# A change to a kernel

A Trainium2 kernel in raw Bass. Each change is traced through the code before it is run; then its result is given, and at the end why.

## The inputs

From the reference program:

~~~python
kernel_name = 'mk_xattn_ffn_d1_seqx_r8_09ea27'
~~~

The reference program's inputs, by name, type and shape:

~~~text
x: float32 [16, 64, 256]
ctx_2048: float32 [16, 64, 256]
L0_xattn_w: float32 [256]
L0_xattn_u: float32 [256]
L0_ffn_gate_w: float32 [256, 32]
L0_ffn_w_gate: float32 [32, 256, 96]
L0_ffn_w_up: float32 [32, 256, 96]
L0_ffn_w_down: float32 [32, 96, 256]
~~~

## The kernel

This version passes the check below. Parts that the changes do not touch are left out, as marked.

~~~python
from contextlib import ExitStack
import concourse.bass as bass
from concourse import mybir
F32 = mybir.dt.float32
F32R = mybir.dt.float32r
BF16 = mybir.dt.bfloat16
ALU = mybir.AluOpType
ACT = mybir.ActivationFunctionType
AX = mybir.AxisListType
P = 128
TOP = 8
EPS = 1e-5
LIMIT = 60.0
class Chain:
    def __init__(self, engine, sem):
        self.engine, self.sem, self.count, self.turn = engine, sem, 0, None
    def add(self, instruction):
        self.count += 1
        instruction.then_inc(self.sem, 1)
        return self.count if self.turn is None else self.turn * self.per_turn + self.count
    def wait(self, value):
        self.engine.wait_ge(self.sem, value)
    def link(self, instruction):
        self.wait(self.add(instruction))
# ... lines 25 to 30 left out
class Unit:
    def __init__(self, n, tile, tiles, slot, norms, capped, by_log=False):
        self.n, self.tile, self.tiles, self.slot = n, tile, tiles, slot
        self.first_norm, self.second_norm = norms or (None, None)
        self.capped = capped
# ... lines 36 to 38 left out
def program(nc, x, ctx_in, decay, bonus, gate_w, w_gate, w_up, w_down, out):
    NB, S, C = x.shape
    E, _, INTER = w_gate.shape
    T = NB * S
    TILES = T // P
    HALF = T // 2
    HT = TILES // 2
    KT = C // P
    BPT = P // S
    NT = 2
    CAP = 2 * (T * TOP // E)
    FT = E * INTER // P
    EG = 4
    GT = EG * INTER // P
    GF = EG * INTER
    QI = P // EG
    GROUPS = E // EG
    assert GT * P == GF and GT * QI == INTER and CAP >= HALF and KT == 2 and GROUPS % 2 == 0
    PART = KT * GF
    assert PART == GT * C
    xt = x.rearrange("b s c -> (b s) c").rearrange("(n p) c -> p n c", p=P)
    ct = ctx_in.rearrange("b s c -> (b s) c").rearrange("(n p) c -> p n c", p=P)
# ... lines 61 to 63 left out
    wd_dram = w_down.rearrange("e (j q) c -> e q j c", q=QI)
    with ExitStack() as stack:
        def sb(name, shape, dt=F32):
            return stack.enter_context(nc.sbuf_tensor(name, shape, dt))
        def sem(name):
            return stack.enter_context(nc.semaphore(name))
        ident = sb("ident", [P, P])
        ident_bf = sb("ident_bf", [P, P], BF16)
# ... lines 72 to 79 stand in the diff
        bonus_sb = sb("bonus_sb", [P, KT])
        near = sb("near", [P, KT])
        shrink = sb("shrink", [P, KT])
        shift = sb("shift", [P, KT])
        gain = sb("gain", [P, KT])
        factors = [sb(f"factors{i}", [P, n * BPT * KT, S]) for i, n in enumerate((NT, 1))]
        gate_sb = sb("gate_sb", [P, KT, E])
        gate_hi = sb("gate_hi", [P, KT, E], F32R)
        gate_lo = sb("gate_lo", [P, KT, E], F32R)
        x_sb = sb("x_sb", [P, TILES, C])
        ctx_sb = sb("ctx_sb", [P, HT, C])
        ctx_tile = sb("ctx_tile", [P, 1, C])
# ... lines 92 to 98 stand in the diff
        def norm_sets(name, shape):
            return [sb(f"{name}{i}", shape(n)) for i, n in enumerate((NT, NT, 1, 1))]
        PAIRS = BPT * KT
        stats, mv = norm_sets("stats", lambda n: [P, n, 6]), norm_sets("mv", lambda n: [P, n, 2])
        var, rstd = norm_sets("var", lambda n: [P, n]), norm_sets("rstd", lambda n: [P, n])
        neg_mean, offset = norm_sets("neg_mean", lambda n: [P, n]), norm_sets("offset", lambda n: [P, n])
        normed = norm_sets("normed", lambda n: [P, n, C])
        keys = sets("keys", lambda n: [P, n * PAIRS, S])
        state = sets("state", lambda n: [P, 2, n * PAIRS, S])
# ... lines 108 to 151 stand in the diff
        ctx_landed, tile_landed = [sem(f"ctx_landed{i}") for i in range(2)], sem("tile_landed")
        small_landed, gate_landed = sem("small_landed"), sem("gate_landed")
# ... lines 154 to 160 stand in the diff
        var_ready, rstd_ready = sem("var_ready"), sem("rstd_ready")
        k_normed, k_turned, v_turned = sem("k_normed"), sem("k_turned"), sem("v_turned")
        weights_ready, keys_ready, den_ready, inv_ready = sem("weights_ready"), sem("keys_ready"), sem("den_ready"), sem("inv_ready")
# ... lines 164 to 173 stand in the diff
        LATER = HT
        def later(n):
            return Unit(n, n + 2, 1, 2, (n * 2, n * 2 + 1), True)
        early = Unit(2, HT, 1, 2, (2, 5), True, by_log=True)
        first_routed = [Unit(n, NT * n, NT, n, None, False) for n in range(2)]
        early_routed = Unit(2, HT, 1, 2, None, True)
        def later_routed(n):
            return Unit(n, n + 2, 1, 2, None, True)
        ROUTED = 2 + LATER
        TURNS = GROUPS // 2
        STEPS = GROUPS * GT
        TURN_STEPS = 2 * GT
        def raw_parts(slot, part):
            r = raw[slot][:, part, :]
            if part < 2:
                return r.rearrange("p (n j q) -> p j n q", j=GT, q=QI)
            return r
        def split_view(w, slot, part):
            v = w[slot][:, part, :]
            if part < 2:
                return v.rearrange("p (j n q) -> p j n q", j=GT, q=QI)
            return v
        def up_weight(w, slot, part, k, j):
            at = (j * KT + k) * P
            return w[slot][:, part, at:at + P]
        def down_weight(w, slot, j):
            return w[slot][:, 2, j * C:(j + 1) * C]
        block = stack.enter_context(nc.Block())
        @block.sync
        def _(sp):
            sp.dma_start(x_sb[:, 0:1, :], xt[:, 0:1, :]).then_inc(x_landed[0], 16)
# ... lines 205 to 237 stand in the diff
                sp.dma_start(ot[:, tiles, :], x1[:, tiles, :]).then_inc(out_stored, 16)
            sp.wait_ge(out_stored, 64)
        @block.gpsimd
        def _(pool):
            pool.sem_inc(t_lo_ready, 1)
# ... lines 243 to 249 stand in the diff
            pool.affine_select(out=ident[:], in_=ident[:], compare_op=ALU.not_equal, fill=1.0, base=0,
                               pattern=[[-1, P]], channel_multiplier=1).then_inc(consts_ready, 1)
            pool.affine_select(out=ident_bf[:], in_=ident_bf[:], compare_op=ALU.not_equal, fill=1.0, base=0,
# ... lines 253 to 261 stand in the diff
                if not isinstance(group, int) or group >= 2:
                    pool.wait_ge(down_done, (group - 1) * GT + 2)
                pool.tensor_tensor(split_view(wlo, slot, part), raw_parts(slot, part),
                                   split_view(whi, slot, part).bitcast(F32), ALU.subtract).then_inc(w_lo_ready, 1)
            pool.wait_ge(consts_ready, 2)
            def power(u, norm):
                pool.wait_ge(var_ready, norm + 1)
                row = u.norm_slot(norm)
                chain.link(pool.tensor_tensor(rstd[row][:], var[row][:], neg_half[:, 0:u.tiles], ALU.pow))
                pool.tensor_tensor(offset[row][:], neg_mean[row][:], rstd[row][:], ALU.mult).then_inc(rstd_ready, 1)
            def keep_low(u):
                pool.wait_ge(h_lo_ready, u.n + 1)
                pool.tensor_copy(h_lo[:, :, bass.ds(u.tile * P, P)], tile_lo[:].bitcast(F32)).then_inc(h_lo_kept, 1)
            for u in (*first_units, early):
                power(u, u.first_norm)
            for part in range(3):
                split_low(0, part, 0)
            for u in first_units:
                power(u, u.second_norm)
            def product_low(n, k):
                pool.wait_ge(t_hi_ready, n + 2)
                pool.wait_ge(down_done, n + 1)
                pool.tensor_tensor(t_lo[k % 2][:], t_sb[:], t_hi[k % 2][:].bitcast(F32), ALU.subtract).then_inc(t_lo_ready, 1)
            def turn(half, it, front, back, final=False):
                for k in range(TURN_STEPS):
                    if not final or k < TURN_STEPS - 1:
                        product_low(it * TURN_STEPS + (half * STEPS + k), k)
# ... lines 289 to 292 left out
                    ahead = k // GT + 1
                    if ahead == 1 or not final:
                        split_low(ahead % 2, k % GT, it * 2 + (half * GROUPS + ahead))
# ... lines 296 to 298 left out
            with pool.Fori(0, TURNS - 2) as again:
                chain.enter(again, 2)
                turn(0, again + 1, later(again + 4), later(again + 3))
            chain.leave(TURNS - 2)
            turn(0, TURNS - 1, None, later(TURNS + 1))
            with pool.Fori(0, TURNS - 1) as it:
                turn(1, it, None, None)
            turn(1, TURNS - 1, None, None, final=True)
        @block.scalar
        def _(act):
            act.dma_start(x_sb[:, 1:NT, :], xt[:, 1:NT, :]).then_inc(x_landed[0], 16)
            act.dma_start(decay_sb[:], decay.rearrange("(p k) -> p k", k=KT)).then_inc(small_landed, 16)
            act.dma_start(bonus_sb[:], bonus.rearrange("(p k) -> p k", k=KT)).then_inc(small_landed, 16)
            act.dma_start(ctx_sb[:, 0:NT, :], ct[:, 0:NT, :]).then_inc(ctx_landed[0], 16)
# ... lines 313 to 315 left out
            chain = Chain(act, act_chain)
            def decay_factors(n, table):
                act.wait_ge(small_landed, 32)
                act.wait_ge(zeroed, 1)
                for k in range(KT):
                    rows = table[:, k * n * BPT:(k + 1) * n * BPT, 1:]
                    nc.scalar.activation(rows, rows, ACT.Exp, bias=decay_sb[:, k:k + 1]).then_inc(factors_ready, 1)
# ... lines 323 to 325 left out
            def exps(u):
                act.wait_ge(k_turned if u.slot < 2 else v_turned, u.n + 1)
                per = u.tiles * BPT
                for to in (keys[u.slot], den_ps[u.slot]):
                    for k in range(KT):
                        rows = slice(k * per, (k + 1) * per)
                        last = nc.scalar.activation(to[:, rows, :], den_ps[u.slot][:, rows, :], ACT.Exp, bias=shift[:, k:k + 1])
                    if to is keys[u.slot]:
                        last.then_inc(weights_ready, 1)
                last.then_inc(keys_ready, 1)
            def norm_apply(u, src, ready, norm):
                act.wait_ge(rstd_ready, norm + 1)
                row = u.norm_slot(norm)
                for t in range(u.tiles):
                    tile = u.tile + t
                    last = nc.scalar.activation(normed[row][:, t, :], src[:, bass.ds(tile, 1), :] if u.slot == 2 else src[:, tile, :],
                                                ACT.Identity, bias=offset[row][:, t:t + 1], scale=rstd[row][:, t:t + 1])
                last.then_inc(ready, 1)
            def norm_x(u):
                act.wait_ge(x_landed[u.slot], 32 if u.slot == 0 else 16)
                norm_apply(u, x_sb, k_normed, u.first_norm)
            def norm_h(u):
                norm_apply(u, x1, h_normed, u.second_norm)
            def invert(u):
# ... lines 350 to 358 stand in the diff
                fr = h_ps[u.slot][:, 0:KT * cols].rearrange("p (k t) -> p k t", k=KT)
                if u.slot < 2:
                    at = u.tile * P
                    nc.scalar.activation(h_hi[:, :, at:at + cols], fr, ACT.Copy).then_inc(h_hi_ready, 1)
                else:
                    nc.scalar.activation(tile_hi[:], fr, ACT.Copy).then_inc(h_hi_ready, 1)
                    act.wait_ge(h_hi_ready, u.n + 1)
                    nc.scalar.activation(h_hi[:, :, bass.ds(u.tile * P, P)], tile_hi[:].bitcast(F32), ACT.Copy)
            def route_exps(u):
                act.wait_ge(max_ready, u.n + 1)
                for t in range(u.tiles):
                    at = wts[u.slot][:, t, :]
# ... lines 371 to 379 stand in the diff
                nc.scalar.activation(table_out[:], table_in[:], ACT.Silu).then_inc(silu_fetched, 1)
            def split_high(slot, part, group):
                act.wait_ge(raw_landed[slot], group * 40 + (80 - slot * 40))
                if not isinstance(group, int) or group >= 2:
                    act.wait_ge(down_done, (group - 1) * GT + 2)
                nc.scalar.activation(split_view(whi, slot, part), raw_parts(slot, part), ACT.Copy).then_inc(w_hi_ready, 1)
            nc.scalar.preload_act_table_set("natural_log_exp_and_others")
            norm_x(first_units[0])
            decay_factors(NT, factors[0])
# ... lines 389 to 393 left out
            decay_factors(1, factors[1])
            act.wait_ge(gate_landed, 16)
            nc.scalar.activation(gate_hi[:], gate_sb[:], ACT.Copy).then_inc(gate_hi_ready, 1)
            invert(first_units[0])
            exps(early)
            for part in range(2):
# ... lines 400 to 406 stand in the diff
                take_h(u)
            invert(early)
            for u in first_routed:
                route_exps(u)
# ... lines 411 to 417 stand in the diff
                act.wait_ge(down_done, n + 1)
                nc.scalar.activation(t_hi[k % 2][:], t_sb[:], ACT.Copy).then_inc(t_hi_ready, 1)
            def turn(half, it, front, back, routed, before=None, first_turn=False, final=False):
                def first_step():
                    if first_turn:
                        for u in first_routed:
                            take_route(u)
                    elif before:
# ... lines 426 to 430 left out
                def all_exps():
                    if front:
                        exps(front)
                    route_exps(routed)
                    fetch_silu(it * 2)
                beside = {0: first_step, 1: norms, 2: lambda: take_h(back), 3: all_exps}
                if not front:
                    beside[5] = lambda: take_route(routed)
                if half == 0 and not first_turn:
                    fetch_silu(it * 2 - 1)
                for k in range(TURN_STEPS):
                    step(it * TURN_STEPS + (half * STEPS + k), k, beside.get(k) if half == 0 else None)
                    ahead = k // GT + 1
                    if ahead == 1 or not final:
                        split_high(ahead % 2, k % GT, it * 2 + (half * GROUPS + ahead))
            turn(0, 0, later(3), early, early_routed, first_turn=True)
            with act.Fori(1, TURNS - 1) as it:
                turn(0, it, later(it + 3), later(it + 2), later_routed(it + 2), later_routed(it + 1))
            turn(0, TURNS - 1, None, later(TURNS + 1), later_routed(TURNS + 1), later_routed(TURNS))
            with act.Fori(0, TURNS - 1) as it:
                turn(1, it, None, None, None)
            turn(1, TURNS - 1, None, None, None, final=True)
        @block.tensor
        def _(pe):
            def turn_kv(u):
                if u is first_units[0]:
                    pe.wait_ge(consts_ready, 1)
# ... lines 458 to 460 left out
                else:
                    pe.wait_ge(tile_landed, (u.n - 1) * 16)
                    if u is not early:
                        pe.wait_ge(h_normed, u.n)
                    context = ctx_tile[:]
                for to, src, turned in ((k_ps[u.slot], normed[u.slot][:], k_turned), (v_ps[u.slot], context, v_turned)):
                    if turned is v_turned and u.slot < 2:
                        pe.wait_ge(ctx_landed[u.slot], 16)
                    for t in range(u.tiles):
                        rows = src[:, t, :].rearrange("p (c k) -> p k c", k=KT)
                        for k in range(KT):
                            at = (k * u.tiles + t) * P
                            last = nc.tensor.transpose(to[:, at:at + P], rows[:, k, :], ident[:])
                    last.then_inc(turned, 1)
            def turn_mixed(u):
                pe.wait_ge(mixed_ready, u.n + 1)
                for t in range(u.tiles):
                    for k in range(KT):
                        at = (t * KT + k) * P
                        last = nc.tensor.transpose(mixed_ps[u.slot][:, at:at + P],
                                                   mixed[u.slot][:, (k * u.tiles + t) * P:(k * u.tiles + t + 1) * P], ident[:])
                last.then_inc(mixed_turned, 1)
            def turn_h(u):
                pe.wait_ge(h_normed, u.n + 1)
                if u.slot == 2:
                    pe.wait_ge(route_ready, u.n)
                    if u is early:
                        pe.wait_ge(counted, 1)
                for t in range(u.tiles):
                    rows = normed[u.norm_slot(u.second_norm)][:, t, :].rearrange("p (c k) -> p k c", k=KT)
                    for k in range(KT):
                        at = (k * u.tiles + t) * P
                        last = nc.tensor.transpose(h_ps[u.slot][:, at:at + P], rows[:, k, :], ident[:])
                last.then_inc(h_turned, 1)
            def logits(u):
                if u is first_routed[0]:
# ... lines 497 to 499 left out
                for t in range(u.tiles):
                    if u.slot < 2:
                        cols = slice((u.tile + t) * P, (u.tile + t + 1) * P)
                        hi, lo = h_hi[:, :, cols], h_lo[:, :, cols]
# ... lines 504 to 506 left out
                    for n, (a, b, k) in enumerate(terms):
                        last = nc.tensor.matmul(logits_ps[u.slot][:, t * E:(t + 1) * E], a[:, k, :], b[:, k, :],
                                                start=(n == 0), stop=(n == len(terms) - 1))
                last.then_inc(logits_ready, 1)
            def first_counts():
                pe.wait_ge(mask_ready, 2)
                pe.wait_ge(consts_ready, 2)
                chosen = [mask[slot][:, t, :] for slot in range(2) for t in range(NT)]
                for n, m in enumerate(chosen):
                    last = nc.tensor.matmul(first_counts_ps, ones_bf[:], m, start=(n == 0), stop=(n == len(chosen) - 1))
                last.then_inc(ranks_ready, 1)
            def ranks(u):
# ... lines 519 to 537 stand in the diff
                terms = [(w, h, k) for k in range(KT) for w, h in ((whi, h_hi), (whi, h_lo), (wlo, h_hi))]
                for i, (w, h, k) in enumerate(terms):
# ... lines 540 to 549 stand in the diff
                    pe.wait_ge(w_lo_ready, group * 3 + 3)
                pe.wait_ge(t_hi_ready, n + 2)
                def product(t, a, b, stop=False):
                    return nc.tensor.matmul(y_tile(t), a[odd][:, t * P:(t + 1) * P], down_weight(b, slot, j), start=False, stop=stop)
                for t in range(HT):
                    product(t, t_hi, whi)
                    product(t, t_hi, wlo)
                pe.wait_ge(t_lo_ready, n + 2)
                for t in range(HT):
                    last = product(t, t_lo, whi, last_step and t % NT == NT - 1)
                    if last_step and t == NT - 1:
                        last.then_inc(y_ready, 1)
                last.then_inc(down_done, 1)
            def keep_clock(count):
                for i in range(count):
                    nc.tensor.matmul(bank[7][:], zeros_bf[:, 0:P], zeros_bf[:], start=(i == 0), stop=(i == count - 1))
            def start_sums():
                for m in range(KT):
                    nc.tensor.matmul(y_ps[m][:], zeros_bf[:, 0:P], zeros_bf[:], start=True, stop=False)
            def turn(half, it, front, back, routed, first_turn=False, last_turn=False):
                for k in range(TURN_STEPS):
# ... lines 571 to 587 stand in the diff
                        project(n + 1, 1, 0, 0, 0, GROUPS)
                    if back and k == 1:
                        turn_h(back)
                    if front and k == 1:
                        turn_kv(front)
                    if back and k == 2:
                        logits(routed)
                    if front and k == 5:
                        turn_mixed(front)
                    if k > 0:
                        down(n - 1, (k - 1) // GT, (k - 1) % GT, (k - 1) % 2, it * 2 + (half * GROUPS + (k - 1) // GT))
                    elif not first_turn:
                        down(n - 1, 1, GT - 1, 1, None)
# ... lines 601 to 611 stand in the diff
            for u in (*first_units, early):
                turn_kv(u)
            pe.wait_ge(inv_ready, 1)
            keep_clock(7)
            turn_mixed(first_units[0])
            turn_mixed(first_units[1])
            keep_clock(12)
            turn_h(first_units[0])
            turn_h(first_units[1])
            logits(first_routed[0])
            logits(first_routed[1])
            project(0, 0, 0, 0, 0, 0)
# ... lines 624 to 630 stand in the diff
            with pe.Fori(1, TURNS - 1) as it:
                turn(0, it, later(it + 3), later(it + 2), later_routed(it + 2))
            turn(0, TURNS - 1, None, later(TURNS + 1), later_routed(TURNS + 1), last_turn=True)
            down(STEPS - 1, 1, GT - 1, 1, None, last_step=True)
            turn(1, 0, None, None, None, first_turn=True)
            with pe.Fori(1, TURNS - 1) as it:
                turn(1, it, None, None, None)
            turn(1, TURNS - 1, None, None, None, last_turn=True)
            down(2 * STEPS - 1, 1, GT - 1, 1, None, last_step=True)
        @block.vector
        def _(dve):
            dve.sem_inc(t1_ready, 1)
            dve.sem_inc(t_ready, 1)
            chain = Chain(dve, dve_chain)
            link = chain.link
# ... lines 646 to 648 left out
            link(nc.vector.memset(table_in[:], 0.0))
            def settle():
                dve.sem_inc(settled, 1)
            def link_settled(instruction):
                chain.link(instruction)
                settle()
            def norm_stats(src, *units):
                rows = [u.norm_slot(u.first_norm if src is x_sb else u.second_norm) for u in units]
                for u, row in zip(units, rows):
# ... lines 658 to 660 left out
                for u, row in zip(units, rows):
                    for t in range(u.tiles):
                        last = nc.vector.bn_aggr(mv[row][:, t, :], stats[row][:, t, :])
                link(last)
                for u, row in zip(units, rows):
                    nc.vector.tensor_scalar(neg_mean[row][:], mv[row][:, :, 0], -1.0, None, ALU.mult)
                    nc.vector.tensor_scalar(var[row][:], mv[row][:, :, 1], EPS, None, ALU.add).then_inc(var_ready, 1)
# ... lines 668 to 670 left out
            def bonus_parts():
                dve.wait_ge(small_landed, 32)
                nc.vector.tensor_scalar(near[:], bonus_sb[:], LIMIT, -LIMIT, ALU.min, ALU.max)
                link(nc.vector.tensor_scalar(shrink[:], bonus_sb[:], -1.0, 0.0, ALU.mult, ALU.min))
# ... lines 675 to 679 left out
            def sums(u):
# ... lines 681 to 684 left out
                link(nc.vector.tensor_scalar(by_row(mixed[s])[:, :, 0:1], p[:, :, 0:1], -1.0 if u.by_log else 1.0, None, ALU.mult))
                dve.wait_ge(weights_ready, u.n + 1)
                weighed = chain.add(nc.vector.tensor_tensor(p, keys[s][:], p, ALU.mult))
                dve.wait_ge(keys_ready, u.n + 1)
                dve.wait_ge(factors_ready, KT if s < 2 else 2 * KT + 1)
                q_done = chain.add(nc.vector.tensor_tensor_scan(flat(state[s][:, 1]), flat(by_decay), flat(q), 0.0, ALU.mult, ALU.add))
                chain.wait(weighed)
                p_done = chain.add(nc.vector.tensor_tensor_scan(flat(state[s][:, 0]), flat(by_decay), flat(p), 0.0, ALU.mult, ALU.add))
                return q_done, p_done
            def fractions(u, q_done, p_done):
# ... lines 695 to 698 left out
                for now, before, done in (den, num) if s < 2 else (num, den):
                    chain.wait(done)
                    for k in range(KT):
                        rows = slice(k * per, (k + 1) * per)
                        last = nc.vector.scalar_tensor_tensor(out=now[:, rows, 1:], in0=now[:, rows, 1:], scalar=gain[:, k:k + 1],
                                                              in1=before[:, rows, 0:S - 1], op0=ALU.mult, op1=ALU.add)
                    if u.by_log and done is q_done:
                        last.then_inc(den_ready, 1)
                    else:
                        latest = chain.add(last)
                return latest
            def invert(u, done):
                chain.wait(done)
                link(nc.vector.reciprocal(inv[u.slot][:], den_ps[u.slot]))
# ... lines 713 to 719 left out
            def mix(u):
                s = u.slot
                inverse = inv[s][:]
                if u.by_log:
                    dve.wait_ge(inv_ready, u.n + 1)
                    link(nc.vector.tensor_tensor(den_ps[s], den_ps[s], inverse, ALU.mult))
                    link(nc.vector.scalar_tensor_tensor(out=inverse, in0=den_ps[s], scalar=2.0, in1=inverse,
                                                        op0=ALU.subtract, op1=ALU.mult))
                nc.vector.tensor_tensor(by_row(mixed[s])[:, :, 1:], num_ps[s][:, :, 1:], inverse[:, :, 1:],
                                        ALU.mult).then_inc(mixed_ready, 1)
            def add_mixed(*units):
                for u in units:
                    dve.wait_ge(mixed_turned, u.n + 1)
                    for t in range(u.tiles):
                        y = mixed_ps[u.slot][:, t * C:(t + 1) * C].rearrange("p (k c) -> p c k", k=KT)
                        last = nc.vector.tensor_tensor(x1[:, u.tile + t, :].rearrange("p (c k) -> p c k", k=KT),
                                                       x_sb[:, u.tile + t, :].rearrange("p (c k) -> p c k", k=KT), y,
                                                       ALU.subtract if u.by_log else ALU.add)
                link_settled(last)
                norm_stats(x1, *units)
            def h_low(u):
                dve.wait_ge(h_hi_ready, u.n + 1)
                cols = slice(u.tile * P, (u.tile + u.tiles) * P) if u.slot < 2 else None
                fr = h_ps[u.slot][:, 0:KT * u.tiles * P].rearrange("p (k t) -> p k t", k=KT)
                hi, lo = (h_hi[:, :, cols], h_lo[:, :, cols]) if u.slot < 2 else (tile_hi[:], tile_lo[:])
                nc.vector.tensor_tensor(lo, fr, hi.bitcast(F32), ALU.subtract).then_inc(h_lo_ready, 1)
            def largest(u):
                dve.wait_ge(logits_ready, u.n + 1)
                n = slice(0, u.tiles)
                nc.vector.tensor_reduce(neg_max[u.slot][:, n], wts[u.slot], AX.X, ALU.max, negate=True).then_inc(max_ready, 1)
            def choose(u):
                dve.wait_ge(expd_ready, u.n + 1)
                settle()
                n = slice(0, u.tiles)
                for t in range(u.tiles):
                    last = nc.vector.max(top[u.slot][:, t, :], wts[u.slot][:, t, :])
                link_settled(last)
                for t in range(u.tiles):
                    nc.vector.match_replace(out=replaced[u.slot][:, t, :], in_to_replace=top[u.slot][:, t, :],
                                            in_values=wts[u.slot][:, t, :], imm_value=-1.0)
# ... lines 760 to 784 stand in the diff
            for u in first_units:
                stats_x(u)
            bonus_parts()
            recur(first_units[0])
            stats_x(early)
            recur(first_units[1])
# ... lines 791 to 794 left out
            in_hand = sums(early)
            dve.wait_ge(gate_hi_ready, 1)
            nc.vector.tensor_tensor(gate_lo[:], gate_sb[:], gate_hi[:].bitcast(F32), ALU.subtract).then_inc(gate_ready, 1)
            h_low(first_units[0])
            fractions(early, *in_hand)
            h_low(first_units[1])
# ... lines 801 to 816 stand in the diff
                dve.wait_ge(t_lo_ready, n + 1)
                nc.vector.tensor_tensor(t_sb[:], u_ps(k)[:], t1_sb[:], ALU.mult).then_inc(t_ready, 1)
            def turn(half, it, front, back, routed):
                beside = {0: [(add_mixed, back), (stats_x, front)], 2: [(h_low, back), (largest, routed)],
                          3: [(choose, routed), (begin_sums, front)], 4: [(end_sums, front)],
                          5: [(mix, front), (weigh, routed)]}
                if not front:
# ... lines 824 to 834 stand in the diff
                        dve.wait_ge(y_ready, half + 1)
                    else:
                        dve.wait_ge(down_done, (half + 1) * STEPS + 2)
                    for t in range(q * NT, (q + 1) * NT):
                        rows = x1[:, half * HT + t, :]
                        last = nc.vector.tensor_tensor(rows, rows, y_tile(t), ALU.add)
                    last.then_inc(out_ready, 1)
            turn(0, 0, later(3), early, early_routed)
            with dve.Fori(0, TURNS - 2) as again:
                chain.enter(again, LINKS)
                turn(0, again + 1, later(again + 4), later(again + 3), later_routed(again + 3))
            chain.leave(TURNS - 2)
            turn(0, TURNS - 1, None, later(TURNS + 1), later_routed(TURNS + 1))
            add_output(0)
            turn(1, 0, None, None, None)
            with dve.Fori(1, TURNS) as it:
                turn(1, it, None, None, None)
            dve.wait_ge(t_hi_ready, 2 * STEPS + 1)
            dve.wait_ge(t_lo_ready, 2 * STEPS)
            dve.wait_ge(down_done, 2 * STEPS)
            nc.vector.tensor_tensor(t_lo[1][:], t_sb[:], t_hi[1][:].bitcast(F32), ALU.subtract).then_inc(t_lo_ready, 1)
# ... lines 856 to 876 left out
~~~

## The check

Each version is built for the chip and then run in the instruction-level simulator with its race detector on. The run must end, and the outputs must be finite and agree with the reference within bounds. A version can fail by a data race, a semaphore race, a deadlock, NaN or inf, wrong values, a read of memory that it has not written, or a refusal by the build. The simulator fills memory that was never written with NaN and refuses most reads of bytes that still belong to an earlier tile.

## Change 1, to the kernel above

~~~diff
--- before.py
+++ after.py
@@ -72,8 +72,6 @@
         ones_bf = sb("ones_bf", [P, P], BF16)
         earlier = sb("earlier", [P, P], BF16)
         zeros_bf = sb("zeros_bf", [P, HALF], BF16)
-        expert3 = sb("expert3", [3 * E, E], BF16)
-        spread = sb("spread", [3 * E, E, QI], BF16)
         table_in, table_out = sb("table_in", [P, 1]), sb("table_out", [P, 1])
         neg_half = sb("neg_half", [P, HT])
         decay_sb = sb("decay_sb", [P, KT])
@@ -92,7 +90,7 @@
         x1 = sb("x1", [P, TILES, C])
         h_hi = sb("h_hi", [P, KT, T], F32R)
         h_lo = sb("h_lo", [P, KT, T], F32R)
-        route = sb("route", [3 * E, T], BF16)
+        route = sb("route", [E, T])
         counts = sb("counts", [P, E])
         def sets(name, shape, dt=F32):
             return [sb(f"{name}{i}", shape(n), dt) for i, n in enumerate((NT, NT, 1))]
@@ -108,44 +106,41 @@
         inv = sets("inv", lambda n: [P, n * PAIRS, S])
         mixed = sets("mixed", lambda n: [P, KT * n * P])
         replaced = sets("replaced", lambda n: [P, n, E])
-        first_rest = [sb(f"first_rest{i}", [P, NT, E]) for i in range(2)]
         rank = sb("rank", [P, 1, E])
         top, neg_max = sets("top", lambda n: [P, n, TOP]), sets("neg_max", lambda n: [P, n])
         top_sum = sets("top_sum", lambda n: [P, 2, n])
         mask = sets("mask", lambda n: [P, n, E], BF16)
-        parts = sets("parts", lambda n: [P, n, 3 * E], BF16)
+        chosen = sets("chosen", lambda n: [P, n, E])
         tile_hi = sb("tile_hi", [P, KT, P], F32R)
         tile_lo = sb("tile_lo", [P, KT, P], F32R)
         raw = [sb(f"raw{i}", [P, 3, PART]) for i in range(2)]
         whi = [sb(f"whi{i}", [P, 3, PART], F32R) for i in range(2)]
         wlo = [sb(f"wlo{i}", [P, 3, PART], F32R) for i in range(2)]
-        s_sb = sb("s_sb", [P, HALF])
+        w_sb = [sb(f"w_sb{i}", [P, HALF]) for i in range(2)]
         t1_sb = sb("t1_sb", [P, HALF])
         t_sb = sb("t_sb", [P, HALF])
         t_hi = [sb(f"t_hi{i}", [P, HALF], F32R) for i in range(2)]
         t_lo = [sb(f"t_lo{i}", [P, HALF], F32R) for i in range(2)]
         bank = [stack.enter_context(nc.psum_tensor(f"bank{i}", [P, 512], F32)) for i in range(8)]
-        y_ps, w_ps = bank[0:2], bank[4]
-        ring = (bank[2], bank[3], bank[6])
+        y_ps = bank[0:2]
+        ring = (bank[2], bank[3], bank[6], bank[4])
         def g_ps(k):
-            return ring[2 * k % 3]
+            return ring[2 * k % 4]
         def u_ps(k):
-            return ring[(2 * k + 1) % 3]
+            return ring[(2 * k + 1) % 4]
         k_ps = [bank[0], bank[2], bank[5]]
         mixed_ps = k_ps
         v_ps = [bank[1], bank[3], bank[5][:, 256:512]]
         h_ps = [bank[1], bank[3], bank[7]]
-        logits_ps = [bank[0][:, 0:NT * E], bank[4][:, 0:NT * E], bank[7][:, 256:256 + E]]
+        logits_ps = [bank[0][:, 0:NT * E], bank[1][:, 0:NT * E], bank[7][:, 256:256 + E]]
         first_counts_ps = bank[7][:, 0:E]
         ranks_ps = bank[7][:, 288:288 + 2 * E]
-        parts_ps = [*(bank[i][:, 256:256 + NT * P // 2].bitcast(BF16) for i in (0, 4)),
-                    bank[7][:, 384:384 + P // 2].bitcast(BF16)]
+        chosen_ps = [*(bank[i][:, 256:256 + NT * P] for i in range(2)), bank[7][:, 384:384 + P]]
         def pairs(ps, n):
             return ps[:, 0:n * PAIRS * S].rearrange("p (b s) -> p b s", s=S)
         den_ps = [pairs(ps, n) for ps, n in zip(k_ps, (NT, NT, 1))]
         num_ps = [pairs(ps, n) for ps, n in zip(v_ps, (NT, NT, 1))]
         wts = [ps.rearrange("p (n e) -> p n e", e=E) for ps in logits_ps]
-        rest = [*first_rest, bank[7][:, 448:448 + E].rearrange("p (n e) -> p n e", e=E)]
         def y_tile(t):
             return y_ps[t // NT][:, t % NT * C:(t % NT + 1) * C]
         x_landed = [sem(f"x_landed{i}") for i in range(3)]
@@ -154,7 +149,7 @@
         raw_landed = [sem(f"raw_landed{i}") for i in range(2)]
         out_stored = sem("out_stored")
         pool_chain, dve_chain, act_chain = sem("pool_chain"), sem("dve_chain"), sem("act_chain")
-        consts_ready, settled, tables_ready = sem("consts_ready"), sem("settled"), sem("tables_ready")
+        consts_ready, settled = sem("consts_ready"), sem("settled")
         zeroed, shift_ready, factors_ready = sem("zeroed"), sem("shift_ready"), sem("factors_ready")
         silu_fetched = sem("silu_fetched")
         gate_hi_ready, gate_ready = sem("gate_hi_ready"), sem("gate_ready")
@@ -164,10 +159,11 @@
         mixed_ready, mixed_turned = sem("mixed_ready"), sem("mixed_turned")
         h_normed, h_turned, h_hi_ready, h_lo_ready = sem("h_normed"), sem("h_turned"), sem("h_hi_ready"), sem("h_lo_ready")
         logits_ready, max_ready, expd_ready = sem("logits_ready"), sem("max_ready"), sem("expd_ready")
-        mask_ready, ranks_ready, parts_ready, parts_turned, route_ready = sem("mask_ready"), sem("ranks_ready"), sem("parts_ready"), sem("parts_turned"), sem("route_ready")
+        mask_ready, ranks_ready, chosen_ready, chosen_turned, route_ready = sem("mask_ready"), sem("ranks_ready"), sem("chosen_ready"), sem("chosen_turned"), sem("route_ready")
         h_lo_kept, counted = sem("h_lo_kept"), sem("counted")
         w_hi_ready, w_lo_ready = sem("w_hi_ready"), sem("w_lo_ready")
-        w_turned, g_ready, u_ready, down_done = sem("w_turned"), sem("g_ready"), sem("u_ready"), sem("down_done")
+        w_landed = [sem(f"w_landed{i}") for i in range(2)]
+        g_ready, u_ready, down_done = sem("g_ready"), sem("u_ready"), sem("down_done")
         s_ready, t1_ready, t_ready, t_hi_ready, t_lo_ready = sem("s_ready"), sem("t1_ready"), sem("t_ready"), sem("t_hi_ready"), sem("t_lo_ready")
         y_ready, out_ready = sem("y_ready"), sem("out_ready")
         first_units = [Unit(n, NT * n, NT, n, (n, n + 3), False, by_log=True) for n in range(2)]
@@ -205,33 +201,40 @@
             sp.dma_start(x_sb[:, NT:2 * NT, :], xt[:, NT:2 * NT, :]).then_inc(x_landed[1], 16)
             sp.dma_start(ctx_sb[:, NT:2 * NT, :], ct[:, NT:2 * NT, :]).then_inc(ctx_landed[1], 16)
             sp.dma_start(x_sb[:, HT:, :], xt[:, HT:, :]).then_inc(x_landed[2], 16)
-            def load(slot, group):
-                experts = bass.ds(group * EG, EG)
+            def load(n):
+                slot, group = n % 2, n % GROUPS
+                experts = slice(group * EG, (group + 1) * EG)
                 for part, w in ((0, wg_dram), (1, wu_dram)):
                     sp.dma_start(raw[slot][:, part, :].rearrange("p (k e i) -> p k e i", k=KT, e=EG),
                                  w[:, :, experts, :]).then_inc(raw_landed[slot], 16)
                 for j in range(GT):
                     sp.dma_start(raw[slot][:, 2, j * C:(j + 1) * C], wd_dram[experts, :, j, :]).then_inc(raw_landed[slot], 16)
-            sp.dma_start(ctx_tile[:], ct[:, HT:HT + 1, :]).then_inc(tile_landed, 16)
-            load(0, 0)
-            load(1, 1)
+            def reload(n):
+                sp.wait_ge(w_hi_ready, (n - 1) * 3)
+                sp.wait_ge(w_lo_ready, (n - 1) * 3)
+                load(n)
+            def spread(n):
+                half, group, slot = n // GROUPS, n % GROUPS, n % 2
+                sp.wait_ge(route_ready, ROUTED if half else 2)
+                if n >= 2:
+                    sp.wait_ge(t1_ready, (n - 1) * GT + 1)
+                rows = route[group * EG:(group + 1) * EG, None, half * HALF:(half + 1) * HALF]
+                sp.dma_start(w_sb[slot][:], rows.to_broadcast([EG, QI, HALF])).then_inc(w_landed[slot], 16)
             def load_context(n):
                 sp.wait_ge(v_turned, n)
-                sp.dma_start(ctx_tile[:], ct[:, bass.ds(n + 2, 1), :]).then_inc(tile_landed, 16)
-            def reload(half, slot, it, group):
-                done = it * 6 + (half * GROUPS + slot + 1) * 3
-                sp.wait_ge(w_hi_ready, done)
-                sp.wait_ge(w_lo_ready, done)
-                load(slot, group)
-            for half in range(2):
-                with sp.Fori(0, TURNS - 1) as it:
-                    if half == 0:
-                        load_context(it + 3)
-                    for slot in range(2):
-                        reload(half, slot, it, it * 2 + (2 + slot))
-                if half == 0:
-                    for slot in range(2):
-                        reload(half, slot, TURNS - 1, slot)
+                sp.dma_start(ctx_tile[:], ct[:, n + 2:n + 3, :]).then_inc(tile_landed, 16)
+            sp.dma_start(ctx_tile[:], ct[:, HT:HT + 1, :]).then_inc(tile_landed, 16)
+            load(0)
+            load(1)
+            load_context(3)
+            reload(2)
+            spread(0)
+            for n in range(1, 2 * GROUPS):
+                spread(n)
+                if n + 2 < 2 * GROUPS:
+                    reload(n + 2)
+                if n in (2, 4):
+                    load_context(n // 2 + 3)
             for quarter in range(4):
                 sp.wait_ge(out_ready, quarter + 1)
                 tiles = slice(quarter * NT, (quarter + 1) * NT)
@@ -243,7 +246,6 @@
             chain = Chain(pool, pool_chain)
             pool.memset(ident[:], 0.0)
             pool.memset(ident_bf[:], 0.0)
-            pool.memset(expert3[:], 0.0)
             pool.memset(zeros_bf[:], 0.0)
             pool.memset(ones_bf[:], 1.0)
             chain.link(pool.memset(earlier[:], 1.0))
@@ -253,9 +255,6 @@
                                pattern=[[-1, P]], channel_multiplier=1)
             pool.affine_select(out=earlier[:], in_=earlier[:], compare_op=ALU.is_gt, fill=0.0, base=0,
                                pattern=[[1, P]], channel_multiplier=-1)
-            for part in range(3):
-                chain.link(pool.affine_select(out=expert3[:], in_=expert3[:], compare_op=ALU.not_equal, fill=1.0,
-                                              base=-part * E, pattern=[[-1, E]], channel_multiplier=1))
             pool.memset(neg_half[:], -0.5).then_inc(consts_ready, 1)
             def split_low(slot, part, group):
                 pool.wait_ge(w_hi_ready, group * 3 + part + 1)
@@ -350,9 +349,6 @@
                 act.wait_ge(den_ready, u.n + 1)
                 chain.link(nc.scalar.activation(inv[u.slot][:], den_ps[u.slot], ACT.Ln))
                 nc.scalar.activation(inv[u.slot][:], inv[u.slot][:], ACT.Exp, scale=-1.0).then_inc(inv_ready, 1)
-            def spread_experts():
-                act.wait_ge(consts_ready, 2)
-                nc.scalar.activation(spread[:], expert3[:, :, None].to_broadcast([3 * E, E, QI]), ACT.Copy).then_inc(tables_ready, 1)
             def take_h(u):
                 act.wait_ge(h_turned, u.n + 1)
                 cols = u.tiles * P
@@ -371,9 +367,9 @@
                     last = nc.scalar.activation(at, at, ACT.Exp, bias=neg_max[u.slot][:, t:t + 1])
                 last.then_inc(expd_ready, 1)
             def take_route(u):
-                act.wait_ge(parts_turned, u.n + 1)
+                act.wait_ge(chosen_turned, u.n + 1)
                 cols = u.tiles * P
-                fr = parts_ps[u.slot][0:3 * E, 0:cols]
+                fr = chosen_ps[u.slot][0:E, 0:cols]
                 nc.scalar.activation(route[:, bass.ds(u.tile * P, cols)], fr, ACT.Copy).then_inc(route_ready, 1)
             def fetch_silu(n):
                 act.wait_ge(silu_fetched, n + 1)
@@ -400,7 +396,6 @@
                 split_high(0, part, 0)
             invert(first_units[1])
             split_high(0, 2, 0)
-            spread_experts()
             for u in first_units:
                 norm_h(u)
             for u in first_units:
@@ -411,7 +406,7 @@
             def step(n, k, between=None):
                 act.wait_ge(g_ready, n + 1)
                 act.wait_ge(t1_ready, n + 1)
-                nc.scalar.activation(s_sb[:], g_ps(k)[:], ACT.Silu).then_inc(s_ready, 1)
+                nc.scalar.activation(g_ps(k)[:], g_ps(k)[:], ACT.Silu).then_inc(s_ready, 1)
                 if between:
                     between()
                 act.wait_ge(t_ready, n + 2)
@@ -519,19 +514,21 @@
                 pe.wait_ge(mask_ready, u.n + 1)
                 nc.tensor.matmul(ranks_ps[:, 0:E], earlier[:], mask[u.slot][:, 0, :], start=True, stop=True)
                 nc.tensor.matmul(ranks_ps[:, E:2 * E], ones_bf[:], mask[u.slot][:, 0, :], start=True, stop=True).then_inc(ranks_ready, 1)
-            def turn_parts(u):
-                pe.wait_ge(parts_ready, u.n + 1)
-                to = parts_ps[u.slot]
+            def turn_chosen(u):
+                if u.capped:
+                    pe.wait_ge(chosen_ready, u.n - 1)
+                else:
+                    pe.wait_ge(mask_ready, u.n + 1)
+                to = chosen_ps[u.slot]
                 for t in range(u.tiles):
-                    last = nc.tensor.transpose(to[0:3 * E, t * P:(t + 1) * P], parts[u.slot][:, t, :], ident_bf[:])
-                last.then_inc(parts_turned, 1)
-            def project(n, half, part, slot, j, group):
+                    last = nc.tensor.transpose(to[0:E, t * P:(t + 1) * P], chosen[u.slot][:, t, :], ident[:])
+                last.then_inc(chosen_turned, 1)
+            def project(n, half, part, slot, k, group):
                 tokens = slice(half * HALF, (half + 1) * HALF)
-                ps, ready = ((g_ps(j), g_ready), (u_ps(j), u_ready))[part]
-                if part == 0 and (not isinstance(n, int) or n >= 2):
-                    pe.wait_ge(t_ready, n)
-                elif part == 1 and (not isinstance(n, int) or n >= 1):
-                    pe.wait_ge(s_ready, n)
+                j = k % GT
+                ps, ready = ((g_ps(k), g_ready), (u_ps(k), u_ready))[part]
+                if not isinstance(n, int) or n >= 2:
+                    pe.wait_ge((t1_ready, t_ready)[part], n)
                 if j == 0:
                     pe.wait_ge(w_hi_ready, group * 3 + (part + 1))
                     pe.wait_ge(w_lo_ready, group * 3 + (part + 1))
@@ -540,10 +537,6 @@
                     last = nc.tensor.matmul(ps[:], up_weight(w, slot, part, k, j), h[:, k, tokens],
                                             start=(i == 0), stop=(i == len(terms) - 1))
                 last.then_inc(ready, 1)
-            def weights(n, half, group):
-                pe.wait_ge(t1_ready, n + 1)
-                nc.tensor.matmul(w_ps[:], spread[:].rearrange("p e i -> p (e i)")[:, bass.ds(group * P, P)],
-                                 route[:, half * HALF:(half + 1) * HALF], start=True, stop=True).then_inc(w_turned, 1)
             def down(n, slot, j, odd, group, last_step=False):
                 if j == 0:
                     pe.wait_ge(w_hi_ready, group * 3 + 3)
@@ -571,17 +564,11 @@
                     n = it * TURN_STEPS + (half * STEPS + k)
                     slot, j = k // GT, k % GT
                     if half or not first_turn or k:
-                        project(n, half, 1, slot, j, it * 2 + (half * GROUPS + slot))
-                    if first_turn and k == 0:
-                        pe.wait_ge(route_ready, ROUTED if half else 2)
-                        if half == 0:
-                            pe.wait_ge(tables_ready, 1)
-                    if j == 0:
-                        weights(n, half, it * 2 + slot)
+                        project(n, half, 1, slot, k, it * 2 + (half * GROUPS + slot))
                     if half == 0 and first_turn and k == 0:
                         pass
                     elif k < TURN_STEPS - 1 or not last_turn:
-                        project(n + 1, half, 0, (k + 1) // GT % 2, (k + 1) % GT,
+                        project(n + 1, half, 0, (k + 1) // GT % 2, (k + 1) % TURN_STEPS,
                                 it * 2 + (half * GROUPS + (k + 1) // GT))
                     elif half == 0:
                         pe.wait_ge(h_lo_kept, LATER)
@@ -601,11 +588,13 @@
                     else:
                         if half:
                             pe.wait_ge(out_ready, 2)
+                        else:
+                            pe.wait_ge(route_ready, 2)
                         start_sums()
                     if back and k == 3:
                         ranks(routed)
                     if back and k == (5 if front else 4):
-                        turn_parts(routed)
+                        turn_chosen(routed)
             pe.sem_inc(down_done, 2)
             pe.wait_ge(consts_ready, 1)
             keep_clock(10)
@@ -624,7 +613,7 @@
             project(0, 0, 1, 0, 0, 0)
             project(1, 0, 0, 0, 1, 0)
             for u in first_routed:
-                turn_parts(u)
+                turn_chosen(u)
             first_counts()
             turn_mixed(early)
             turn(0, 0, later(3), early, early_routed, first_turn=True)
@@ -760,25 +749,20 @@
                 link(nc.vector.reduce_sum(top_sum[u.slot][:, 0, n], top[u.slot][:, n, :], AX.X))
                 nc.vector.reciprocal(top_sum[u.slot][:, 1, n], top_sum[u.slot][:, 0, n])
                 link(nc.vector.tensor_scalar(mask[u.slot][:, n, :], replaced[u.slot][:, n, :], 0.0, None, ALU.is_lt))
+                to = wts if u.capped else chosen
                 for t in range(u.tiles):
-                    last = nc.vector.scalar_tensor_tensor(out=wts[u.slot][:, t, :], in0=wts[u.slot][:, t, :],
+                    last = nc.vector.scalar_tensor_tensor(out=to[u.slot][:, t, :], in0=wts[u.slot][:, t, :],
                                                           scalar=top_sum[u.slot][:, 1, t:t + 1], in1=mask[u.slot][:, t, :],
                                                           op0=ALU.mult, op1=ALU.mult)
                 last.then_inc(mask_ready, 1)
                 dve.wait_ge(mask_ready, u.n + 1)
             def weigh(u):
                 s, n = u.slot, slice(0, u.tiles)
-                if u.capped:
-                    dve.wait_ge(ranks_ready, u.n)
-                    link(nc.vector.tensor_tensor(rank[:, 0, :], ranks_ps[:, 0:E], counts[:], ALU.add))
-                    link(nc.vector.scalar_tensor_tensor(out=wts[s][:, n, :], in0=rank[:, n, :], scalar=float(CAP),
-                                                        in1=wts[s][:, n, :], op0=ALU.is_lt, op1=ALU.mult))
-                    link(nc.vector.tensor_tensor(counts[:], counts[:], ranks_ps[:, E:2 * E], ALU.add))
-                part = [parts[s][:, n, i * E:(i + 1) * E] for i in range(3)]
-                link(nc.vector.tensor_copy(part[0], wts[s][:, n, :]))
-                link(nc.vector.tensor_tensor(rest[s][:, n, :], wts[s][:, n, :], part[0], ALU.subtract))
-                link(nc.vector.tensor_copy(part[1], rest[s][:, n, :]))
-                nc.vector.tensor_tensor(part[2], rest[s][:, n, :], part[1], ALU.subtract).then_inc(parts_ready, 1)
+                dve.wait_ge(ranks_ready, u.n)
+                link(nc.vector.tensor_tensor(rank[:, 0, :], ranks_ps[:, 0:E], counts[:], ALU.add))
+                nc.vector.scalar_tensor_tensor(out=chosen[s][:, n, :], in0=rank[:, n, :], scalar=float(CAP),
+                                               in1=wts[s][:, n, :], op0=ALU.is_lt, op1=ALU.mult).then_inc(chosen_ready, 1)
+                link(nc.vector.tensor_tensor(counts[:], counts[:], ranks_ps[:, E:2 * E], ALU.add))
             def count_first():
                 dve.wait_ge(ranks_ready, 1)
                 nc.vector.tensor_copy(counts[:], first_counts_ps).then_inc(counted, 1)
@@ -801,16 +785,15 @@
             largest(first_routed[0])
             choose(first_routed[0])
             largest(first_routed[1])
-            weigh(first_routed[0])
             choose(first_routed[1])
-            weigh(first_routed[1])
             mix(early)
             count_first()
-            def step(n, k, group):
-                dve.wait_ge(w_turned, group + 1)
+            def step(n, k, spreads):
+                slot = k // GT
+                dve.wait_ge(w_landed[slot], spreads * 16)
                 dve.wait_ge(s_ready, n + 1)
                 dve.wait_ge(t_ready, n + 1)
-                nc.vector.tensor_tensor(t1_sb[:], w_ps[:], s_sb[:], ALU.mult).then_inc(t1_ready, 1)
+                nc.vector.tensor_tensor(t1_sb[:], g_ps(k)[:], w_sb[slot][:], ALU.mult).then_inc(t1_ready, 1)
                 dve.wait_ge(t1_ready, n + 2)
                 dve.wait_ge(u_ready, n + 1)
                 dve.wait_ge(t_hi_ready, n + 1)
@@ -824,11 +807,11 @@
                     beside[4] = [(weigh, routed)]
                     del beside[5]
                 for k in range(TURN_STEPS):
-                    step(it * TURN_STEPS + (half * STEPS + k), k, it * 2 + (half * GROUPS + k // GT))
+                    step(it * TURN_STEPS + (half * STEPS + k), k, it + (half * TURNS + 1))
                     for stage, u in beside.get(k, []):
                         if u:
                             stage(u)
-            LINKS = 21
+            LINKS = 17
             def add_output(half):
                 for q in range(2):
                     if q == 0:
~~~

### Trace

1. Hunks in order.
- SBUF: `expert3`, `spread`, `first_rest`, `s_sb` go; `route` becomes fp32 [E, T]; `parts` becomes fp32 `chosen`; `w_sb` is two [P, HALF] buffers.
- PSUM: `ring` gains bank 4; `logits_ps[1]` moves to bank 1; `chosen_ps` takes banks 0, 1 (256:512) and bank 7 (384:512).
- Semaphores: `chosen_ready`, `chosen_turned`, `w_landed[0..1]` come; `parts_ready`, `parts_turned`, `tables_ready`, `w_turned` go.
- Sync: unrolled `load`, `reload`, `spread`, `load_context`.
- Pool and ACT: `expert3` setup and `spread_experts` go; Silu runs in place in PSUM.
- PE: `turn_chosen`, new `project` waits, no `weights`, `route_ready` wait moved.
- DVE: `choose` writes `chosen`, shorter `weigh`, `step` reads `w_sb`, `LINKS = 17`.

2. Sizes. `bank[7][:], ..., zeros_bf[:]` gives HALF = 512, T = 1024, HT = 4, C = 256, NT*P = 256. `raw_landed` grows by 80 per load: 2 + GT DMAs = 5, so GT = 3, TURN_STEPS = 6, INTER = 96. `later(TURNS + 1)` is the last unit and ROUTED = 6, so TURNS = 4, GROUPS = 8, E = 32, STEPS = 24. SBUF grows by about 4 KiB per partition.

3. `LINKS`. Old capped `weigh`: 3 + 3 links = 6. New: 2. 21 − 4 = 17, which matches.

4. Ring. g(k) alternates banks 2, 6 and u(k) banks 3, 4; six steps per turn keep the parity. `t1_ready` starts at 1, so step m leaves m + 2. g of step n overwrites the bank of step n − 2, whose last reader leaves `t1_ready` = n; the wait is `(t1_ready, t_ready)[part], n`. The same holds for u with `t_ready`. Silu waits `g_ready`, and the DVE product waits `s_ready`. It reads one PSUM input, `g_ps(k)`, which is legal. Steps 0 and 1 use the same banks 2, 3, 6 as before, and bank 4 has no earlier user now.

5. `spread(n)` counts. Slot n % 2 was read in group n − 2, last step (n−1)*3 − 1, leaving `t1_ready` = (n−1)*3 + 1: the quoted wait. n = 2 waits 4 (step 2); n = 15 waits 43 (step 41). The DVE waits `(it + half*4 + 1)*16`: group 0 needs 16, group 8 needs 80 (fifth spread on slot 0), group 15 needs 128. One spread per slot is in flight. The DMA source keeps partitions in dim 0 and repeats with step 0, which the Trainium skill, DMA: Bandwidth & Descriptors, allows for a source; 4*32*512 elements equal 128*512.

6. Sync order, deadlock? `reload(n+2)` waits for splits of group n, `(n+1)*3`. Those are done during group n − 1 and need only `spread(n−1)`, already issued. `load_context(4)` waits `v_turned` ≥ 4 (turn 0, k = 1) and stands after `spread(2)`; its consumer is step 7. `load_context(5)` serves step 13 and follows `spread(4)` (step 8) and `reload(6)`. `spread(8)` needs `route_ready` = 6, given at step 23, which needs only `spread(7)`. `spread(0)` needs `route_ready` 2 from ACT `first_step`, after Silu of step 0, needing no `w_sb`. No cycle appears.

7. Removed waits. PE's `route_ready` wait in half 0 now stands before `start_sums`, which overwrites banks 0 and 1 after `take_route` has read them. In half 1, the `h_hi` copy of unit 5 has no increment, but it precedes later ACT increments, and the `h_lo_kept` wait stays. Removing the `chain.link` on `expert3` removes Pool's wait before `memset(neg_half).then_inc(consts_ready)`. `ident_bf` and `earlier` are selected just before it; the increment is attached to a later instruction of the same queue, and the memset touches neither tensor. PE reads `earlier` only in `ranks`, many Pool increments later. Lines 289 to 298, with Pool's chain counts, are left out, and `chain.enter` takes its base at entry.

8. `logits_ps[1]` in bank 1. Bank 1 is `h_ps[0]`, read by ACT `take_h(0)` and DVE `h_low(0)` over columns 0:512. `logits(1)` reads `h_lo` of unit 1; its waits are in lines 497 to 499, left out. DVE issues `h_low(0)` before `h_low(1)`, and `h_low(0)` waits `h_hi_ready`, so any wait for unit 1's `h_lo` covers both readers.

9. `turn_chosen` for the first units. It writes bank 0, 256:512, after `mask_ready` ≥ 1. The last DVE reader of bank 0 is the `scalar_tensor_tensor` carrying that increment; its inputs are PSUM `wts` and SBUF `mask`. ACT's `route_exps(0)` precedes through `expd_ready`. Unit 1 and bank 1 match at `mask_ready` ≥ 2. `chosen[0..1]` is written there before its first read. An fp32 transpose of [128, 32] with `ident` gives [32, 128] in fp32 PSUM, copied into fp32 `route`.

10. `turn_chosen` for capped units. `chosen_ready` counts only capped units: unit 2 gives 1, and the wait is `u.n - 1` = 1; unit 5 waits 4. The count is right. What does the increment cover? Old `weigh` put `parts_ready` on its last instruction, after the linked `counts` update. New order:
 - `scalar_tensor_tensor(out=chosen...).then_inc(chosen_ready, 1)`
 - `link(tensor_tensor(counts[:], counts[:], ranks_ps[:, E:2 * E], ALU.add))`

 The second reads bank 7, columns 320:352, all 128 partitions, after the increment. PE, released by `chosen_ready`, transposes into `chosen_ps[2][0:E]`, bank 7, columns 384:512, partitions 0 to 31. Same bank, quadrant 0 shared.

11. Does another wait order them? In turn 0, DVE runs `weigh(early_routed)` after step 5. PE at k = 5 waits `t1_ready`/`t_ready` values from steps up to 4, `w_hi_ready` and `w_lo_ready` of group 2, `mixed_ready` from `mix(front)` (before `weigh`), `t_hi_ready` and `t_lo_ready` in `down(4)`, then `chosen_ready`. All these increments precede the `counts` read. That read increments only `dve_chain`, and no printed PE line waits on it. So the transpose and the read are unordered. ACT's `take_route` read of bank 7 follows `chosen_turned` only, so it is unordered with the DVE read too. The Trainium skill, PSUM — Partial Sum Buffer, states that two engines on one bank and quadrant collide even at disjoint columns, and that guarding goes by bank. It repeats for units 3, 4, 5.

12. Remaining reuse. `chosen[2]` is rewritten after `ranks_ready` of the next unit, which PE issues after the previous transpose. The next `turn_h` waits `route_ready` ≥ u.n and `h_normed`, the latter after DVE's linked `counts` update. Both hold.

13. Weighing. Counts, ring, sync order and operands hold. The first fault is the missing order in step 10, present in the semaphore graph on every schedule and first met at the end of turn 0. The bytes are disjoint, so a check by address alone would let it pass; as bank conflicts count as races, the forecast is a data race on bank 7.

Verdict before the run: it fails with a data race (chance of passing: 30 in 100).

### Result

The version failed with a data race.

~~~text
PsumBankConflict: PSUM bank conflict (core 0): PE WRITE(bank7) and the earlier DVE READ(bank7) both use PSUM bank 7, partitions 0-31, and nothing orders them: the earlier instruction is DVE instruction #137 and engine PE is only synchronized with DVE instructions through #136.
Prior Instruction I-2802 : DVE TensorTensor out=[dt.float32@counts_set:[[32, 128], [1, 32]]] in=[dt.float32@counts_set:[[32, 128], [1, 32]], dt.float32@bank7_set+320:[[512, 128], [1, 32]]] op=AluOpType.add  update:S[dve_chain]++1
Current Instruction I-1447 :  PE Matmult wait:S[chosen_ready]>=1 out=[dt.float32@bank7_set+384:[[512, 32], [1, 128]]] in=[dt.float32@ident_set:[[128, 128], [1, 128]], dt.float32@chosen2_set:[[32, 128], [1, 32]]] start_tensor_calc=True stop_tensor_calc=True is_transpose=True tile_size=(128, 32) tile_position=(0, 0)  update:S[chosen_turned]++1
~~~

## Trying a fix

Steps 10 and 11 found it: I-2802, DVE #137, is the `counts` update reading bank 7 from column 320; I-1447 is the capped transpose at column 384, released by `chosen_ready` >= 1, which covers DVE only through #136. The increment must follow that read.

~~~diff
--- before.py
+++ after.py
@@ -761,7 +761,7 @@
                 dve.wait_ge(ranks_ready, u.n)
                 link(nc.vector.tensor_tensor(rank[:, 0, :], ranks_ps[:, 0:E], counts[:], ALU.add))
+                link(nc.vector.tensor_tensor(counts[:], counts[:], ranks_ps[:, E:2 * E], ALU.add))
                 nc.vector.scalar_tensor_tensor(out=chosen[s][:, n, :], in0=rank[:, n, :], scalar=float(CAP),
                                                in1=wts[s][:, n, :], op0=ALU.is_lt, op1=ALU.mult).then_inc(chosen_ready, 1)
-                link(nc.vector.tensor_tensor(counts[:], counts[:], ranks_ps[:, E:2 * E], ALU.add))
             def count_first():
                 dve.wait_ge(ranks_ready, 1)
~~~

`rank` is computed before `counts` changes, so the weights stay the same. The linked update finishes before the product that raises `chosen_ready`, now the last DVE access to bank 7 in `weigh`; units 2 to 5 share the cure. Two links remain, so `LINKS = 17` holds. The next write of `rank` follows a later `ranks_ready`, which PE raises after `chosen_ready`. The remaining risk is a later fault that the early stop hid. Chance of passing: 85 in 100.

The patched version passed the check.

The passing run confirms that ordering the `counts` read before `chosen_ready` clears the conflict and that `LINKS = 17` still fits; it was not run on a chip. The patch cures the fault: the bank is now released only after both reads of `ranks_ps` and the read of `wts`. The printed code shows no other place to mend.

## Why change 1 failed

The deciding rule is in the message and in the Trainium skill, PSUM — Partial Sum Buffer: two engines must be ordered per bank and quadrant, even at disjoint columns. In the original kernel the `counts` update was linked and stood before `then_inc(parts_ready, 1)`, which protected it.

A chip would be harmed whenever the two accesses overlap, which nothing in the failing version prevents (not run): that page gives `PSUM_COLLISION`, status 1004, and mostly wrong data for the reader, here `counts`.

The trace in hindsight. Steps 10 and 11 decided it. Step 2 is false in "grows by about 4 KiB": `w_sb` and `route` add 4096 + 2048 bytes, `s_sb`, `spread`, `expert3` and `first_rest` free 2048 + 2048 + 64 + 512, and `chosen` saves 320, a net 1152 bytes. Step 7 is false where it calls lines 289 to 298 left out: lines 293 to 295 are printed. Its "`chain.enter` takes its base at entry" was a guess about left-out lines; step 8 rested on left-out waits. The message settles step 13's doubt: the check goes by bank, not address. The second fault in step 11, `take_route` against the `counts` read, is absent from the patched version, where that read precedes `chosen_ready`.

To carry over. When a change shortens a stage or moves a `then_inc` that releases another engine onto a PSUM bank, list the instructions that the releasing engine issues after the increment. Check that each one that touches the same bank and quadrant, whatever the columns, is ordered with the other engine's access by some other wait.
